# Node-row staging and write-out in the first phase: x load split, wider y_rows with a three-part store, reordered ScalarE prologue

A Trainium2 kernel in raw Bass, reviewed for correctness before it was run.

## The reference

~~~python
import numpy as np
import jax
import jax.numpy as jnp
def _softmax(x, axis=-1):
    return jax.nn.softmax(x, axis=axis)
def _gelu(x):
    return jax.nn.gelu(x, approximate=True)
def _silu(x):
    return jax.nn.silu(x)
def _sigmoid(x):
    return jax.nn.sigmoid(x)
def _layernorm(x, axis=-1, eps=1e-05):
    m = jnp.mean(x, axis=axis, keepdims=True)
    v = jnp.var(x, axis=axis, keepdims=True)
    return (x - m) / jnp.sqrt(v + eps)
def _scatter_add(tgt, idx, src, axis=0):
    return tgt.at[idx].add(src)
def _segment_sum(src, seg, n):
    return jax.ops.segment_sum(src, seg, n)
kernel_name = 'mk_gnn_resnorm_d2_gnn_r8_6657ee'
def setup_inputs(seed: int=0):
    np.random.seed(seed)
    _w = jnp.asarray
    def _rec_inputs():
        import jax
        import jax.numpy as jnp
        _gk = jax.random.key(seed)
        x = -0.000202 + 1 * jax.random.normal(jax.random.fold_in(_gk, 1), (6250, 128), jnp.float32)
        _s = jax.random.randint(jax.random.fold_in(_gk, 2), (100000,), 0, 6250, jnp.int32)
        _d = jax.random.randint(jax.random.fold_in(_gk, 3), (100000,), 0, 6250, jnp.int32)
        _loop = jnp.arange(6250, dtype=jnp.int32)
        src = jnp.concatenate([_s, _d, _loop])
        dst = jnp.concatenate([_d, _s, _loop])
        _o = jnp.argsort(dst, stable=True)
        src = src[_o]
        dst = dst[_o]
        edge_type_9 = jax.random.randint(jax.random.fold_in(_gk, 13), (206250,), 0, 9, jnp.int32)
        return (x, src, dst, edge_type_9)
    x, src, dst, edge_type_9 = _rec_inputs()
    def _L0_gnn_setup():
        import jax, jax.numpy as jnp
        import numpy as np
        NUM_EDGE_TYPES = 8
        HIDDEN = 128
        N_NODES = 6250
        N_EDGES = 75000
        def _gru_cell(x, h, W_ih, W_hh, b_ih, b_hh):
            H = h.shape[-1]
            gi = x @ W_ih.T + b_ih
            gh = h @ W_hh.T + b_hh
            i_r, i_z, i_n = (gi[:, :H], gi[:, H:2 * H], gi[:, 2 * H:])
            h_r, h_z, h_n = (gh[:, :H], gh[:, H:2 * H], gh[:, 2 * H:])
            r = jax.nn.sigmoid(i_r + h_r)
            z = jax.nn.sigmoid(i_z + h_z)
            n = jnp.tanh(i_n + r * h_n)
            return (1.0 - z) * n + z * h
        key = jax.random.key(seed)
        ks = jax.random.split(key, 10)
        H = HIDDEN
        h = jax.random.normal(ks[0], (N_NODES, H), dtype=jnp.float32)
        edge_index = jax.random.randint(ks[1], (2, N_EDGES), 0, N_NODES, dtype=jnp.int32)
        edge_type = jax.random.randint(ks[2], (N_EDGES,), 0, NUM_EDGE_TYPES + 1, dtype=jnp.int32)
        s = 1.0 / np.sqrt(H)
        W_msg = jax.random.uniform(ks[3], (H, H), jnp.float32, -s, s)
        b_msg = jax.random.uniform(ks[4], (H,), jnp.float32, -s, s)
        edge_embed = jax.random.normal(ks[5], (NUM_EDGE_TYPES + 1, H), dtype=jnp.float32)
        W_ih = jax.random.uniform(ks[6], (3 * H, H), jnp.float32, -s, s)
        W_hh = jax.random.uniform(ks[7], (3 * H, H), jnp.float32, -s, s)
        b_ih = jax.random.uniform(ks[8], (3 * H,), jnp.float32, -s, s)
        b_hh = jax.random.uniform(ks[9], (3 * H,), jnp.float32, -s, s)
        return {'h': h, 'edge_index': edge_index, 'edge_type': edge_type, 'num_nodes': N_NODES, 'W_msg': W_msg, 'b_msg': b_msg, 'edge_embed': edge_embed, 'W_ih': W_ih, 'W_hh': W_hh, 'b_ih': b_ih, 'b_hh': b_hh}
    _L0_gnn_all = _L0_gnn_setup()
    _L0_gnn_in = {k: v for k, v in _L0_gnn_all.items() if k in ('W_msg', 'b_msg', 'edge_embed', 'W_ih', 'W_hh', 'b_ih', 'b_hh')}
    del _L0_gnn_all
    def _L1_gnn_setup():
        import jax, jax.numpy as jnp
        import numpy as np
        NEG_SLOPE = 0.2
        key = jax.random.key(seed)
        k1, k2, k3, k4, k5 = jax.random.split(key, 5)
        N, D, E = (1250, 128, 80000)
        feat = jax.random.normal(k1, (N, D), dtype=jnp.float32)
        fc_weight = jax.random.normal(k2, (D, D), dtype=jnp.float32) / jnp.sqrt(jnp.float32(D))
        attn = jax.random.normal(k3, (1, 1, D), dtype=jnp.float32) * 0.1
        eps = jnp.zeros((1,), dtype=jnp.float32)
        src = jax.random.randint(k4, (E,), 0, N, dtype=jnp.int32)
        dst = jax.random.randint(k5, (E,), 0, N, dtype=jnp.int32)
        return {'feat': feat, 'fc_weight': fc_weight, 'attn': attn, 'eps': eps, 'src': src, 'dst': dst}
    _L1_gnn_all = _L1_gnn_setup()
    _L1_gnn_in = {k: v for k, v in _L1_gnn_all.items() if k in ('fc_weight', 'attn', 'eps')}
    del _L1_gnn_all
    return {'x': x, 'src': src, 'dst': dst, 'edge_type_9': edge_type_9, 'L0_gnn_W_msg': _L0_gnn_in['W_msg'], 'L0_gnn_b_msg': _L0_gnn_in['b_msg'], 'L0_gnn_edge_embed': _L0_gnn_in['edge_embed'], 'L0_gnn_W_ih': _L0_gnn_in['W_ih'], 'L0_gnn_W_hh': _L0_gnn_in['W_hh'], 'L0_gnn_b_ih': _L0_gnn_in['b_ih'], 'L0_gnn_b_hh': _L0_gnn_in['b_hh'], 'L1_gnn_fc_weight': _L1_gnn_in['fc_weight'], 'L1_gnn_attn': _L1_gnn_in['attn'], 'L1_gnn_eps': _L1_gnn_in['eps']}
def reference(x, src, dst, edge_type_9, L0_gnn_W_msg, L0_gnn_b_msg, L0_gnn_edge_embed, L0_gnn_W_ih, L0_gnn_W_hh, L0_gnn_b_ih, L0_gnn_b_hh, L1_gnn_fc_weight, L1_gnn_attn, L1_gnn_eps):
    import jax
    import jax.numpy as jnp
    def _L0_gnn_ref(h, edge_index, edge_type, num_nodes, W_msg, b_msg, edge_embed, W_ih, W_hh, b_ih, b_hh):
        import jax, jax.numpy as jnp
        import numpy as np
        NUM_EDGE_TYPES = 8
        HIDDEN = 128
        N_NODES = 6250
        N_EDGES = 75000
        def _gru_cell(x, h, W_ih, W_hh, b_ih, b_hh):
            H = h.shape[-1]
            gi = x @ W_ih.T + b_ih
            gh = h @ W_hh.T + b_hh
            i_r, i_z, i_n = (gi[:, :H], gi[:, H:2 * H], gi[:, 2 * H:])
            h_r, h_z, h_n = (gh[:, :H], gh[:, H:2 * H], gh[:, 2 * H:])
            r = jax.nn.sigmoid(i_r + h_r)
            z = jax.nn.sigmoid(i_z + h_z)
            n = jnp.tanh(i_n + r * h_n)
            return (1.0 - z) * n + z * h
        src = edge_index[0]
        dst = edge_index[1]
        src_h = h[src] @ W_msg.T + b_msg
        emb = edge_embed[jnp.clip(edge_type, 0, NUM_EDGE_TYPES)]
        msg = src_h + emb
        messages = jax.ops.segment_sum(msg, dst, num_segments=num_nodes)
        h_new = _gru_cell(messages, h[:num_nodes], W_ih, W_hh, b_ih, b_hh)
        result = jnp.zeros_like(h).at[:num_nodes].set(h_new)
        return result
    def _L1_gnn_ref(feat, fc_weight, attn, eps, src, dst):
        import jax, jax.numpy as jnp
        import numpy as np
        NEG_SLOPE = 0.2
        N = feat.shape[0]
        proj = feat @ fc_weight.T
        el = proj[src]
        er = proj[dst]
        a = attn.reshape(-1)
        e = jnp.sum(jax.nn.leaky_relu(el + er, NEG_SLOPE) * a, axis=-1)
        gate = jax.nn.sigmoid(jnp.sum(el * er, axis=-1))
        w = jax.nn.sigmoid(e * gate)
        msg = feat[src] * w[:, None]
        neigh_sum = jax.ops.segment_sum(msg, dst, num_segments=N)
        deg = jax.ops.segment_sum(jnp.ones_like(w), dst, num_segments=N)
        neigh = neigh_sum / jnp.maximum(deg, 1.0)[:, None]
        rst = (1.0 + eps[0]) * feat + neigh
        return rst
    edge_index = jnp.stack([src, dst])
    x = _layernorm(x + _L0_gnn_ref(x, edge_index, edge_type_9, 6250, L0_gnn_W_msg, L0_gnn_b_msg, L0_gnn_edge_embed, L0_gnn_W_ih, L0_gnn_W_hh, L0_gnn_b_ih, L0_gnn_b_hh), axis=-1)
    x = _layernorm(x + _L1_gnn_ref(x, L1_gnn_fc_weight, L1_gnn_attn, L1_gnn_eps, src, dst), axis=-1)
    return x
_drawn_inputs = setup_inputs
def setup_inputs(seed=0):
    import zlib
    import numpy as np
    out = dict(_drawn_inputs(seed))
    spreads = {}
    factors = {'L0_gnn_b_ih': 8.0, 'L0_gnn_b_hh': 8.0, 'L1_gnn_fc_weight': 2.898, 'L1_gnn_attn': 3.083}
    for name, (base, spread) in spreads.items():
        noise = np.random.default_rng([zlib.crc32(name.encode()), seed]).standard_normal(out[name].shape)
        drawn = base * np.exp(spread * noise) if base else spread * noise
        out[name] = jnp.asarray(drawn.astype(out[name].dtype))
    for name, factor in factors.items():
        out[name] = (out[name] * factor).astype(out[name].dtype)
    return out
~~~

## The kernel before

This version passed the check below.

Parts that the change does not touch are left out, as marked.

~~~python
from contextlib import ExitStack, contextmanager
import concourse.bass as bass
from concourse import mybir
F32 = mybir.dt.float32
F32R = mybir.dt.float32r
F16 = mybir.dt.float16
BF16 = mybir.dt.bfloat16
I32 = mybir.dt.int32
I16 = mybir.dt.int16
ALU = mybir.AluOpType
ACT = mybir.ActivationFunctionType
AX = mybir.AxisListType
RMAX = bass.bass_isa.ReduceOp.max
P = 128
CHUNK = 7
NC = 4
GROUP = CHUNK * NC
STEP = 4
NS = GROUP // STEP
EXPAND = 5
TURN = 6
HALF = 3
NODES = P
QUAD = 4
W = 6
CG = P // W
ROWS = CG * W
GB = ROWS // CG
BATCH = 7
RING = 2 * BATCH
CB = 3
GATHERED = 16
ROUND = 5
PER_ROUND = 3
LEAD = 3
PIECE_B = 4
PIECE = 512
LN_EPS = 1e-5
LEAK = 0.2
FAR = 1.0e6
def graph_layers(nc, x, src, dst, edge_type, W_msg, b_msg, edge_embed, W_ih, W_hh, b_ih, b_hh,
                 fc_weight, attn, eps, out):
    N, D = x.shape
    E = src.shape[0]
    NT = edge_embed.shape[0]
    assert D == P and W_ih.shape == (3 * D, D)
    NG = -(-E // (P * GROUP))
    TILES = NG * GROUP
    QN = QUAD * NODES
    NQ = -(-N // QN)
    NTL = NQ * QUAD
    SPANS = -(-N // P)
    NPAD = NTL * NODES
    MAXB = NG * SPANS
    KW = -(-(MAXB + 1) // P)
    GC = NG - GATHERED
    BESIDE = GATHERED - 1
    CT = GC * GROUP
    CGN = CT // CG
    NBK = -(-CT // ROWS)
    CTX = NBK * P
    LO = P - NT
    HI = -(-N // LO)
    HW = HI * W
    xf, xr = N // HI, N % HI
    LOX = xf + (xr > 0)
    PIECES = -(-HI // PIECE_B)
    HALF_P = PIECES // 2
    HALF_B = HALF_P * PIECE_B
    YW = 2 * D
    GW = YW + NT + (YW + NT) % 2
    GE = P * GROUP
    WIDE = max(NPAD, NTL * D)
    assert CT == CGN * CG and CGN % 2 == 0 and BESIDE % PER_ROUND == 0 and (2 * CG) % RING == 0 and (2 * CG) % CB == 0
    assert N + P <= NPAD + 1 and HW <= 512 and GW <= 512 and NBK <= 12 and HALF_B <= xr and LOX <= LO
    assert 4 * CTX <= NPAD and NPAD % PIECE == 0 and E >= GE and 7 * QUAD < N // NODES and CT * P <= E - E % GE
    assert (N + 1) * 2473 < 2 ** 24 and all((n + 1) * 2473 >> 17 == n // HI for n in range(N))
    rows = nc.dram_tensor("rows", [NPAD, 2 * D], F32).ap()
    parts = nc.dram_tensor("parts", [NPAD, 3 * D], BF16).ap()
    first_of = nc.dram_tensor("first_of", [1, P * KW], I32).ap()
    column_of = nc.dram_tensor("column_of", [1, P * KW], I32).ap()
    edge_of = nc.dram_tensor("edge_of", [1, P * KW], I32).ap()
    first_row = nc.dram_tensor("first_row", [1, P * KW], F32).ap()
    dst_rows = nc.dram_tensor("dst_rows", [P, TILES], F32).ap()
    NBT = -(-TILES // P)
    dst_row = nc.dram_tensor("dst_row", [1, NBT * P * P], I16).ap()
    y_rows = nc.dram_tensor("y_rows", [LOX * HI, YW], F32).ap()
    dst_left = nc.dram_tensor("dst_left", [TILES, P], F32).ap()
    with ExitStack() as whole:
        def sb(name, shape, dt, ctx=whole):
            return ctx.enter_context(nc.sbuf_tensor(name, shape, dt))
        def psum(name, shape, dt, ctx):
            return ctx.enter_context(nc.psum_tensor(name, shape, dt))
        def sem(name):
            return whole.enter_context(nc.semaphore(name))
        sums = sb("sums", [P, NPAD], F32)
        bodies_i = sb("bodies_i", [P, 1], I32)
        trips_i = sb("trips_i", [P, 1], I32)
        skip_i = sb("skip_i", [P, 1], I32)
        rest_i = sb("rest_i", [P, 1], I32)
        iota_f = sb("iota_f", [P, P], F32)
        ident = sb("ident", [P, P], F32)
# ... lines 103 to 118 left out
        scaled = sem("scaled")
        y_out = sem("y_out")
        left_out = sem("left_out")
        dst_out = sem("dst_out")
        tables_out = sem("tables_out")
        types_in = sem("types_in")
        @contextmanager
        def every_body(eng):
# ... lines 127 to 139 left out
        iota_h = sb("iota_h", [P, P], F16, layer0)
        y_parts = sb("y_parts", [P, HI, YW], F32R, layer0)
        first_k = sb("first_k", [P, KW], F32, layer0)
        first_ki = sb("first_ki", [P, KW], I32, layer0)
# ... lines 144 to 148 left out
        with ExitStack() as ph:
            tiles_i = sb("tiles_i", [P, 3, NBK, P], I32, ph)
            dst_t = sb("dst_t", [P, TILES], F32, ph)
            coded = sb("coded", [P, max(4 * CTX, 2 * KW * NG)], F32, ph)
            stage = sb("stage", [P, HI, D], F32, ph)
            x_t = sb("x_t", [P, 2, PIECE_B * P], F32, ph)
            y_t = sb("y_t", [P, 2, PIECE_B * P], F32, ph)
            t_parts = sb("t_parts", [NT, YW], F32R, ph)
            def wide(where, i):
                return where[0:ROWS, i * CTX:(i + 1) * CTX].rearrange("p (b e) -> p b e", e=P)
            scaled_i, high_i = wide(coded, 0).bitcast(I32), wide(coded, 1).bitcast(I32)
            low_f, near = wide(coded, 2), wide(coded, 3)
            rest_f = wide(coded, 0)
            code_0, away, good, code = (wide(sums, i) for i in range(4))
# ... lines 163 to 197 left out
            x_ps = w_ps[:].rearrange("p (u i) f -> p u (i f)", u=2)
            y_ps = psum("y_ps", [P, 2, PIECE_B, D], F32, ph)
            small_ps = psum("small_ps", [P, 512], F32, ph)
            tiles_set = sem("tiles_set")
# ... lines 202 to 204 left out
            stage_set = sem("stage_set")
            stage_in = [sem(f"stage_in{i}") for i in range(2)]
            weights_in = sem("weights_in")
            small_in = sem("small_in")
# ... lines 209 to 221 left out
            head_summed = sem("head_summed")
            coding = sem("coding")
            low_done = sem("low_done")
            nearing = sem("nearing")
            code_done = sem("code_done")
# ... lines 227 to 231 left out
            hi_cut = sem("hi_cut")
            lo_cut = sem("lo_cut")
            tables_done = sem("tables_done")
            prep = sem("prep")
# ... lines 236 to 243 left out
            bf, br = CT // ROWS, CT % ROWS
            half_b = [(0, HALF_B), (HALF_B, HI)]
            CODE_AT, KIND_AT = 2, 4
            def in_banks(b):
                return t_ps[:, b // 4, b % 4 * ROWS:(b % 4 + 1) * ROWS]
            def blocks_of(k):
                return k * PIECE_B, min((k + 1) * PIECE_B, HI)
            with nc.Block() as block:
                @block.sync
                def _(sp):
                    sp.wait_ge(tiles_set, 1)
                    for j, edges in ((1, dst), (0, src), (2, edge_type)):
                        sp.dma_start(tiles_i[0:ROWS, j, 0:bf, :],
                                     edges[0:bf * ROWS * P].rearrange("(b p e) -> p b e", p=ROWS, e=P)
                                     ).then_inc(tiles_in[j], 16)
                        if br:
                            sp.dma_start(tiles_i[0:br, j, bf, :],
                                         edges[bf * ROWS * P:CT * P].rearrange("(p e) -> p e", e=P)
                                         ).then_inc(tiles_in[j], 16)
                    def load_x(i):
                        b0, b1 = half_b[i]
                        sp.dma_start(stage[0:xf, b0:b1, :],
                                     x[0:xf * HI, :].rearrange("(p b) f -> p b f", b=HI)[:, b0:b1, :]
                                     ).then_inc(stage_in[i], 16)
                        if xr:
                            sp.dma_start(stage[xf:xf + 1, b0:min(b1, xr), :],
                                         x[xf * HI + b0:xf * HI + min(b1, xr), :].rearrange("(p b) f -> p b f", p=1)
                                         ).then_inc(stage_in[i], 16)
                    sp.wait_ge(stage_set, 1)
                    load_x(0)
                    sp.wait_ge(pads_done, 1)
                    sp.dma_start(dst_i[:, 0:full * GROUP].rearrange("p (g j) -> p g j", j=GROUP),
                                 dst[0:full * GE].rearrange("(g p j) -> p g j", p=P, j=GROUP)).then_inc(targets_in, 16)
                    at, p0 = full * GE, skip_p
                    if skip_l:
                        sp.dma_start(dst_i[p0:p0 + 1, full * GROUP + skip_l:TILES],
                                     dst[at:at + GROUP - skip_l].rearrange("(p j) -> p j", p=1)
                                     ).then_inc(targets_in, 16)
                        at, p0 = at + GROUP - skip_l, p0 + 1
                    if p0 < P:
                        sp.dma_start(dst_i[p0:P, full * GROUP:TILES], dst[at:E].rearrange("(p j) -> p j", j=GROUP)
                                     ).then_inc(targets_in, 16)
                    load_x(1)
                    sp.wait_ge(t_done, 2)
                    sp.dma_start(y_parts[LO:P, :, :].bitcast(F32),
                                 t_parts[:].bitcast(F32).unsqueeze(1).to_broadcast([NT, HI, YW])).then_inc(types_in, 16)
                    sp.wait_ge(left_done, 1)
                    sp.dma_start(dst_left[0:bf * ROWS, :].rearrange("(b p) e -> p b e", p=ROWS),
                                 left_f[:, 0:bf, :]).then_inc(left_out, 16)
                    if br:
                        sp.dma_start(dst_left[bf * ROWS:CT, :], left_f[0:br, bf, :]).then_inc(left_out, 16)
                    sp.wait_ge(dst_done, 1)
                    sp.dma_start(dst_left[CT:TILES, :].rearrange("t e -> (t e)").rearrange("(g p j) -> p g j", p=P,
                                                                                       j=GROUP),
                                 dst_t[:, CT:TILES].rearrange("p (g j) -> p g j", j=GROUP)).then_inc(left_out, 16)
                    sp.dma_start(dst_rows, dst_t[:]).then_inc(dst_out, 16)
                    sp.wait_ge(lo_cut, HALF_P)
                    sp.dma_start(y_rows.rearrange("(p b) f -> p b f", b=HI)[:, 0:HALF_B, :],
                                 y_parts[0:LOX, 0:HALF_B, :].bitcast(F32)).then_inc(y_out, 16)
                @block.gpsimd
                def _(pool):
                    pool.memset(stage[96:P, :, :], 0.0).then_inc(stage_set, 1)
                    pool.wait_ge(stage_set, 1)
                    pool.memset(ident[:], 0.0).then_inc(zeroed, 1)
                    pool.memset(head_of[:], 0.0).then_inc(zeroed, 1)
                    pool.memset(spread_of[:], 0.0).then_inc(zeroed, 1)
                    pool.wait_ge(zeroed, 3)
                    pool.affine_select(out=ident[:], in_=ident[:], compare_op=ALU.not_equal, fill=1.0, base=0,
                                       pattern=[[-1, P]], channel_multiplier=1).then_inc(select_done, 1)
                    pool.affine_select(out=head_of[:], in_=head_of[:], compare_op=ALU.not_equal, fill=1.0, base=0,
                                       pattern=[[-CG, GB], [0, CG]], channel_multiplier=1).then_inc(heads_done, 1)
                    pool.affine_select(out=spread_of[:], in_=spread_of[:], compare_op=ALU.not_equal, fill=1.0,
                                       base=0, pattern=[[-CG, GB], [-1, CG], [0, W]], channel_multiplier=1
                                       ).then_inc(heads_done, 1)
# ... lines 318 to 324 left out
                def _(act):
# ... lines 326 to 339 left out
                    def copy_table(j):
# ... lines 341 to 343 left out
                        if rest:
                            act.copy(tab[:, j, whole_banks * 4 * ROWS:NBK * ROWS], t_ps[:, whole_banks, 0:rest])
                        act.copy(tab[:, j, 0:whole_banks * 4 * ROWS].rearrange("p (b c) -> p b c", b=whole_banks),
                                 t_ps[:, 0:whole_banks, 0:4 * ROWS]).then_inc(turned_out, 1)
                    def copy_x(k):
                        b0, b1 = blocks_of(k)
                        act.wait_ge(x_turned, k + 1)
                        if k >= 2:
                            act.wait_ge(yt_made, k - 1)
                        act.copy(x_t[:, k % 2, 0:(b1 - b0) * P], x_ps[:, k % 2, 0:(b1 - b0) * P]).then_inc(x_copied, 1)
                    def copy_yt(k):
                        b0, b1 = blocks_of(k)
                        act.wait_ge(yt_made, k + 1)
                        if k >= 2:
                            act.wait_ge(y_made, k - 1)
                        act.copy(y_t[:, k % 2, 0:(b1 - b0) * P], x_ps[:, k % 2, 0:(b1 - b0) * P]).then_inc(yt_copied, 1)
                    def cut_high(k):
                        b0, b1 = blocks_of(k)
                        act.wait_ge(y_made, k + 1)
                        act.copy(y_parts[0:LO, b0:b1, 0:D], y_ps[0:LO, k % 2, 0:b1 - b0, :]).then_inc(hi_cut, 1)
                    act.wait_ge(w_turned, 8)
                    act.copy(wT[:, 0:4, :], w_ps[:, 0:4, :]).then_inc(w_copied, 1)
                    act.copy(wT[:, 4:8, :], w_ps[:, 4:8, :]).then_inc(w_copied, 1)
                    act.wait_ge(coding, 2)
                    act.copy(low_f, high_i).then_inc(low_done, 1)
                    copy_table(0)
                    for k in range(PIECES + 2):
                        if k < PIECES:
                            copy_x(k)
                        if 1 <= k <= PIECES:
                            copy_yt(k - 1)
                        if k >= 2:
                            cut_high(k - 2)
                        if k == CODE_AT:
                            copy_table(1)
                        if k == KIND_AT:
                            copy_table(2)
                @block.tensor
                def _(pe):
                    def turn(what):
# ... lines 384 to 392 left out
                    pe.matmul(small_ps[0:ROWS, 0:NBK], head_of[0:ROWS, :, :].rearrange("p g t -> p (g t)"),
                              base_f[0:ROWS, :], start=True, stop=True).then_inc(head_summed, 1)
                    pe.matmul(small_ps[0:1, 128:128 + NBK * GB], ones[0:ROWS, :],
                              heads[0:ROWS, :, :].rearrange("p b g -> p (b g)"), start=True, stop=True
                              ).then_inc(head_summed, 1)
                    pe.wait_ge(low_done, 1)
                    turn(low_f)
                    pe.wait_ge(base_done, 4)
                    for g in range(GB):
                        mm = pe.matmul(small_ps[0:ROWS, 256 + g * NBK:256 + (g + 1) * NBK],
                                       spread_of[0:ROWS, g, :, :].rearrange("p t d -> p (t d)"),
                                       from_head[0:ROWS, :], start=True, stop=True)
                    mm.then_inc(head_summed, 1)
                    def turn_x(k):
                        b0, b1 = blocks_of(k)
                        pe.wait_ge(stage_in[int(k >= HALF_P)], 16 * (1 + (xr > 0)))
                        if k >= 2:
                            pe.wait_ge(yt_copied, k - 1)
                        for b in range(b0, b1):
                            t = pe.transpose(x_ps[:, k % 2, (b - b0) * P:(b - b0 + 1) * P], stage[:, b, :], ident[:])
                        t.then_inc(x_turned, 1)
                    def make_yt(k):
                        b0, b1 = blocks_of(k)
                        pe.wait_ge(x_copied, k + 1)
                        pe.matmul(x_ps[:, k % 2, 0:(b1 - b0) * P], wT[:, 0, :], x_t[:, k % 2, 0:(b1 - b0) * P],
                                  start=True, stop=True).then_inc(yt_made, 1)
                    def make_y(k):
                        b0, b1 = blocks_of(k)
                        pe.wait_ge(yt_copied, k + 1)
                        if k >= 2:
                            pe.wait_ge(lo_cut, k - 1)
                        for i in range(b1 - b0):
                            t = pe.transpose(y_ps[:, k % 2, i, :], y_t[:, k % 2, i * P:(i + 1) * P], ident[:])
                        t.then_inc(y_made, 1)
                    pe.wait_ge(w_copied, 2)
                    for k in range(PIECES + 2):
                        if k < PIECES:
                            turn_x(k)
                        if 1 <= k <= PIECES:
                            make_yt(k - 1)
                        if k >= 2:
# ... lines 434 to 443 left out
                def _(dve):
                    def cut_low(k):
                        b0, b1 = blocks_of(k)
                        dve.wait_ge(hi_cut, k + 1)
                        dve.tensor_tensor(y_parts[0:LO, b0:b1, D:YW], y_ps[0:LO, k % 2, 0:b1 - b0, :],
                                          y_parts[0:LO, b0:b1, 0:D].bitcast(F32), ALU.subtract).then_inc(lo_cut, 1)
                    last = slice(full * GROUP, TILES)
                    dve.memset(tiles_i[:, :, NBK - 1, :], 0).then_inc(tiles_set, 1)
# ... lines 452 to 466 left out
                    dve.wait_ge(tiles_in[0], whole_tile)
                    dve.tensor_scalar(scaled_i, src_w, 1.0, 2473.0, ALU.add, ALU.mult).then_inc(coding, 1)
                    dve.wait_ge(coding, 1)
                    dve.tensor_single_scalar(high_i, scaled_i, 17, ALU.arith_shift_right).then_inc(coding, 1)
                    dve.wait_ge(coding, 2)
                    dve.scalar_tensor_tensor(out=rest_f, in0=high_i, scalar=-float(HI), in1=src_w,
                                             op0=ALU.mult, op1=ALU.add).then_inc(coding, 1)
                    dve.wait_ge(coding, 3)
                    dve.wait_ge(low_done, 1)
                    dve.wait_ge(tiles_in[2], whole_tile)
                    dve.tensor_scalar(kind_f, tiles_i[0:ROWS, 2, :, :], 0.0, float(NT - 1), ALU.max, ALU.min
# ... lines 478 to 504 left out
                    dve.wait_ge(t_cut, 1)
                    dve.tensor_tensor(t_parts[:, D:YW], table[:], t_parts[:, 0:D].bitcast(F32), ALU.subtract
                                      ).then_inc(t_done, 1)
                    dve.wait_ge(head_summed, 2)
                    dve.tensor_tensor(from_head[0:ROWS, :], base_f[0:ROWS, :], small_ps[0:ROWS, 0:NBK], ALU.subtract
                                      ).then_inc(base_done, 1)
                    dve.tensor_copy(base_i[:].rearrange("o b g -> o (b g)"), small_ps[0:1, 128:128 + NBK * GB]
                                    ).then_inc(base_done, 1)
                    dve.wait_ge(coding, 3)
                    dve.wait_ge(nearing, 1)
                    dve.scalar_tensor_tensor(out=code_0, in0=rest_f, scalar=float(W), in1=near,
                                             op0=ALU.mult, op1=ALU.add).then_inc(coding, 1)
                    dve.wait_ge(base_done, 3)
                    dve.tensor_tensor(away, near, from_head[0:ROWS, :].unsqueeze(2).to_broadcast(shape), ALU.add
                                      ).then_inc(coding, 1)
                    dve.tensor_scalar(good, near, float(W), None, ALU.is_lt).then_inc(coding, 1)
                    dve.wait_ge(coding, 6)
                    dve.scalar_tensor_tensor(out=good, in0=near, scalar=0.0, in1=good, op0=ALU.is_ge, op1=ALU.mult
                                             ).then_inc(coding, 1)
                    dve.wait_ge(coding, 7)
                    dve.scalar_tensor_tensor(out=good, in0=away, scalar=float(P), in1=good, op0=ALU.is_lt,
                                             op1=ALU.mult).then_inc(coding, 1)
                    dve.wait_ge(coding, 8)
                    dve.scalar_tensor_tensor(out=good, in0=away, scalar=0.0, in1=good, op0=ALU.is_ge, op1=ALU.mult
                                             ).then_inc(coding, 1)
                    dve.wait_ge(coding, 9)
                    dve.scalar_tensor_tensor(out=code, in0=code_0, scalar=1.0, in1=good, op0=ALU.add, op1=ALU.mult
                                             ).then_inc(code_done, 1)
                    dve.tensor_reduce(least[0:ROWS, :], good, AX.XY, ALU.min).then_inc(coding, 1)
                    dve.wait_ge(code_done, 1)
                    dve.scalar_tensor_tensor(out=left_f, in0=good, scalar=FAR, in1=dst_w, op0=ALU.mult, op1=ALU.add
# ... lines 536 to 547 left out
                    dve.tensor_reduce(ext[:, 0:NG], dst_t[:].rearrange("p (g j) -> p g j", j=GROUP),
                                      AX.X, ALU.min).then_inc(ext_done, 1)
                    dve.wait_ge(coding, 10)
                    dve.tensor_scalar(ext[0:ROWS, 2 * NG:2 * NG + 1], least[0:ROWS, :], -1.0, 1.0,
                                      ALU.mult, ALU.add)
# ... lines 553 to 618 left out
                    dve.scalar_tensor_tensor(out=first_k[:], in0=last_past[:], scalar=FAR, in1=first_k[:],
                                             op0=ALU.mult, op1=ALU.add).then_inc(tables_done, 1)
                    for k in range(6, PIECES):
                        cut_low(k)
        with layer0 as ph:
            got = sb("got0", [P, NC, CHUNK, GW], F32R, ph)
            cols_sb = sb("cols", [P, 2, HI, ROWS], F32R, ph)
            left = sb("left", [P, RING, P], BF16, ph)
            right = sb("right", [P, RING, HW], BF16, ph)
            now = sb("now", [P, 2, 3, CG], F32, ph)
            turned_s = sb("turned_s", [P, 2, YW], F32, ph)
            place = sb("place", [P, 2, P], F32, ph)
            c_ps = psum("c_ps", [P, CB, 512], F32, ph)
# ... lines 632 to 666 left out
            PAIRS = CGN // 2
            POST, BLOCKS = 5, 2
            ROUNDS = BESIDE // PER_ROUND
            SPACE = 2 * CG * ROUND // PER_ROUND
            TILE_AT = {SPACE * u + 5 + (SPACE - 6) * n // GROUP: (u, n) for u in range(PER_ROUND) for n in range(GROUP)}
            HOT_AT = {SPACE * u + 1 + SPACE // NC * c: (u, c) for u in range(PER_ROUND) for c in range(NC)}
            BEGIN_AT = {SPACE * u: u for u in range(PER_ROUND)}
            TYPES_AT = {SPACE * u + 2: u - 1 for u in range(PER_ROUND)}
            POST_AT = {SPACE * u + 7: u - 1 for u in range(PER_ROUND)}
            ADD_AT = {SPACE * u + SPACE // 2: u - 1 for u in range(PER_ROUND)}
            DRAIN_AT = {SPACE * u + SPACE - 1: u for u in range(PER_ROUND)}
# ... lines 678 to 680 left out
            def every_left(eng):
                trips = eng.value_load(trips_i[0:1, 0:1], min_val=1, max_val=2 * MAXB)
                with eng.Fori(0, trips) as k:
                    yield k
            @contextmanager
            def every_rest(eng):
                trips = eng.value_load(rest_i[0:1, 0:1], min_val=1, max_val=2 * MAXB)
                with eng.Fori(0, trips) as k:
                    yield k
            with nc.Block() as block:
                @block.sync
                def _(sp):
                    for to, table_k in ((first_of, first_ki), (column_of, column_ki), (edge_of, edge_ki),
                                        (first_row, first_k)):
                        sp.dma_start(to.rearrange("o (p w) -> (o p) w", w=KW), table_k[:]).then_inc(tables_out, 16)
                    sp.dma_start(y_rows.rearrange("(p b) f -> p b f", b=HI)[:, HALF_B:HI, :],
                                 y_parts[0:LOX, HALF_B:HI, :].bitcast(F32)).then_inc(y_out, 16)
                    sp.wait_ge(left_out, 16 * (2 + (CT % ROWS > 0)))
                    sp.wait_ge(dst_out, 16)
                    sp.wait_ge(tables_out, 64)
                    body, bodies, tmp = (sp.alloc_register(f"{name}_left") for name in ("body", "bodies", "tmp"))
                    sp.reg_mov(body, sp.value_load(skip_i[0:1, 0:1], min_val=1, max_val=MAXB))
                    sp.reg_mov(bodies, sp.value_load(bodies_i[0:1, 0:1], min_val=1, max_val=MAXB))
                    with every_left(sp) as k:
                        at_body = sp.snap(body, min_val=0, max_val=P * KW - 1)
                        col = column(sp, at_body)
                        at_edge = edges_at(sp, at_body)
                        def load_idx(c):
                            sp.wait_ge(summed, NC * k + c + 1)
                            sp.sem_inc(begun, 1)
                            sp.dma_start(idx[:, c, :], of_body(src, at_edge, c * CHUNK, CHUNK)
                                         ).then_inc(idx_in[c], 16)
# ... lines 713 to 719 left out
                        sp.dma_start(first_now[:], first_row[:, bass.ds(at_body, 1)].to_broadcast([P, 1])
                                     ).then_inc(body_in, 16)
                        sp.dma_start(at_now[0:1, 0:1], first_of[:, bass.ds(at_body, 1)]).then_inc(body_in, 16)
                        load_idx(NC - 1)
                        sp.reg_alu(body, body, 1, op=ALU.add)
                        sp.reg_alu(tmp, body, bodies, op=ALU.is_lt)
                        sp.reg_alu(body, body, tmp, op=ALU.mult)
                @block.gpsimd
                def _(pool):
                    pool.wait_ge(left_out, 16 * (2 + (CT % ROWS > 0)))
                    pool.wait_ge(dst_out, 16)
                    for at in range(0, NPAD, PIECE):
                        pool.memset(sums[:, at:at + PIECE], 0.0).then_inc(zeroed0, 1)
                    pool.memset(got[:, :, :, YW + NT:GW].bitcast(F32), 0.0).then_inc(zeroed0, 1)
                    pool.wait_ge(zeroed0, NPAD // PIECE + 2)
                    pool.wait_ge(y_out, 32)
                    with every_left(pool) as k:
                        for c in range(NC):
                            pool.wait_ge(idx_in[c], 16 * k + 16)
                            pool.sem_inc(begun, 1)
                            for i in range(CHUNK):
                                pool.indirect_dma_start(
                                    got[:, c, i, 0:YW].bitcast(F32), None, y_rows,
                                    bass.IndirectOffsetOnAxis(ap=idx[:, c, i:i + 1], axis=0)
                                ).then_inc(gathered[c], 16)
                @block.vector
                def _(dve):
                    def columns_of(g, h):
                        dve.tensor_copy(now[:, h, :, :], tab[:, :, bass.ds(CG * g, CG)]).then_inc(now_done, 1)
                    def add_group(g, at):
                        dve.wait_ge(posted, g + 3)
# ... lines 751 to 768 left out
                    def make_hot(j, c):
# ... lines 770 to 772 left out
                        dve.tensor_tensor(
                            got[:, c, :, YW:YW + NT],
                            type_now[:, c * CHUNK:(c + 1) * CHUNK].unsqueeze(2).to_broadcast([P, CHUNK, NT]),
                            iota_f[:, 0:NT].unsqueeze(1).to_broadcast([P, CHUNK, NT]), ALU.is_equal)
# ... lines 777 to 793 left out
                    def g_first_added(k, h):
                        return isinstance(k, int) and k == 1 and h == 0
                    def make_pair(k, first, p=None, r=None):
                        for h in range(2):
# ... lines 798 to 862 left out
                def _(act):
                    def copy_sums(g, h):
                        act.wait_ge(applied, g + 1)
                        act.wait_ge(posted, g + 1)
                        act.copy(turned_s[0:ROWS, h, :], span_ps[0:ROWS, h, 0:YW]).then_inc(s_copied, 1)
                    def drain(j):
                        act.wait_ge(summed, NC * j + NC + NC)
                        act.wait_ge(body_posted, j + 2)
                        act.copy(body_s[:], sum_ps[:, 0:GW]).then_inc(drained, 1)
                    def copy_types(j):
                        act.wait_ge(types_turned, j + 2)
                        act.wait_ge(body_posted, j + 2)
                        act.copy(types_s[:], body_ps[0:NT, P:2 * P]).then_inc(types_copied, 1)
                    def copy_pair(k, first, p=None, r=None):
                        for h in range(2):
                            g = 2 * k + h
                            for t in range(CG):
                                n = 2 * CG * k + CG * h + t
                                act.wait_ge(counted, n + 1)
                                if t == 0 and not first:
                                    act.wait_ge(applied, g - 1)
                                act.copy(cols_sb[:, h, :, t * W:(t + 1) * W],
                                         c_ps[:, (CG * h + t) % CB, 0:HW].rearrange("p (h d) -> p h d", d=W)
                                         ).then_inc(c_copied, 1)
# ... lines 887 to 910 left out
                def _(pe):
                    def apply(g, h, b0, b1):
                        for b in range(b0, b1):
                            mm = pe.matmul(span_ps[0:ROWS, h, 0:YW], cols_sb[:, h, b, :], y_parts[:, b, :],
                                           start=(b == 0), stop=(b == HI - 1))
                            if b == HI - 1:
                                mm.then_inc(applied, 1)
                    def ready(g):
# ... lines 919 to 939 left out
                    def turn_types(j):
                        pe.wait_ge(drained, j + 2)
                        pe.wait_ge(types_copied, j + 2)
                        pe.wait_ge(body_added, j + 2)
                        pe.matmul(body_ps[0:NT, P:2 * P], body_s[:, YW:YW + NT], ident[:],
                                  start=True, stop=True).then_inc(types_turned, 1)
                    def post_body(j):
# ... lines 947 to 979 left out
                    pe.sem_inc(body_posted, 1)
                    pe.wait_ge(types_in, 16)
                    count_pair(0, True)
                    for k in range(1, LEAD):
# ... lines 984 to 1001 left out
        with ExitStack() as ph:
# ... lines 1003 to 1031 left out
            with nc.Block() as block:
# ... lines 1033 to 1089 left out
                def _(act):
# ... lines 1091 to 1094 left out
                    def copy_x(q):
                        act.wait_ge(xt_done, q + 1)
                        act.copy(work[:, cols_of(q)], x_ps[:, q % 2, :]).then_inc(xt_copied, 1)
                    copy_x(0)
                    for q in range(NQ):
# ... lines 1100 to 1164 left out
        with ExitStack() as ph:
# ... lines 1166 to 1185 left out
            with nc.Block() as block:
# ... lines 1187 to 1236 left out
                def _(act):
                    act.sem_inc(f_copied, 2)
                    act.sem_inc(p_copied, 2)
                    def copy_quad(h, b):
                        q = h * 2 + b
                        act.wait_ge(f_turned, q + 1)
                        act.wait_ge(p_done, q + 1)
                        act.copy(f_s[:, b, :], f_ps[:, b, 0:QN]).then_inc(f_copied, 1)
                        act.wait_ge(p_done, q + 3)
                        act.copy(proj[:, bass.ds(q * QUAD, QUAD), :], p_ps[:, b, :, :])
                        act.copy(split[:, bass.ds(q * QUAD, QUAD), 0, :], p_ps[:, b, :, :]).then_inc(p_copied, 1)
                    each_quad(act, copy_quad)
                @block.gpsimd
# ... lines 1250 to 1270 left out
        with ExitStack() as ph:
# ... lines 1272 to 1327 left out
            LATE = 2
            half_of = ((0, HALF), (HALF, NS - HALF))
            with nc.Block() as block:
# ... lines 1331 to 1392 left out
                def _(pool):
                    with every_body(pool) as k:
                        for c in range(NS):
                            if c in (0, HALF):
                                pool.wait_ge(idx_in[int(c > 0)], 16 * k + 16)
                                pool.sem_inc(begun, 1)
                            pool.wait_ge(summed, NS * k + c + 1)
# ... lines 1400 to 1520 left out
                def _(act):
                    def match(c, k):
                        m = NS * k + c
                        act.wait_ge(dst_in[int(c >= HALF)], 16 * k + 16)
                        act.wait_ge(less_done, k + 1)
                        act.wait_ge(hot_done, m + 1)
# ... lines 1527 to 1543 left out
                    for c in range(TURN):
                        act.wait_ge(dst_in[int(c >= HALF)], 16)
                        act.wait_ge(less_done, 1)
                        act.wait_ge(hot_done, c + 1)
# ... lines 1548 to 1620 left out
        with ExitStack() as ph:
# ... lines 1622 to 1635 left out
            LAST = NQ - 1
# ... lines 1637 to 1712 left out
_INS = ['x', 'src', 'dst', 'edge_type_9', 'L0_gnn_W_msg', 'L0_gnn_b_msg', 'L0_gnn_edge_embed', 'L0_gnn_W_ih',
        'L0_gnn_W_hh', 'L0_gnn_b_ih', 'L0_gnn_b_hh', 'L1_gnn_fc_weight', 'L1_gnn_attn', 'L1_gnn_eps']
def kernel(**inputs):
# ... lines 1716 to 1721 left out
    for name in _INS:
        a = _np.ascontiguousarray(inputs[name])
        arrays[f"in_{name}_dram"] = a
        args.append(nc.dram_tensor(f"in_{name}_dram", a.shape, _mybir.dt.from_np(a.dtype), kind="ExternalInput").ap())
    out = nc.dram_tensor("out_0_dram", inputs['x'].shape, _mybir.dt.float32, kind="ExternalOutput").ap()
# ... lines 1727 to 1730 left out
~~~

## The change

The change moves more of the preparation traffic off the critical path before the first gather. Each half of x is loaded as a 112-partition DMA plus a small remainder, so that the bulk spreads over all sixteen DMA engines. `y_rows` grows to 128 partitions of `HI` rows, so that its stores also span all partitions. A second `y_rows` store is issued in the first block once eleven pieces are cut, leaving only the last nine blocks for the next block. ScalarE makes `low_f` before it copies the turned weights, so that PE and VectorE get it sooner.

~~~diff
--- before.py
+++ after.py
@@ -62,12 +62,15 @@
     LO = P - NT
     HI = -(-N // LO)
     HW = HI * W
     xf, xr = N // HI, N % HI
+    xe = xf // 16 * 16
     LOX = xf + (xr > 0)
     PIECES = -(-HI // PIECE_B)
     HALF_P = PIECES // 2
     HALF_B = HALF_P * PIECE_B
+    LATE_P = PIECES - 3
+    LATE_B = LATE_P * PIECE_B
     YW = 2 * D
     GW = YW + NT + (YW + NT) % 2
     GE = P * GROUP
     WIDE = max(NPAD, NTL * D)
@@ -83,9 +86,9 @@
     first_row = nc.dram_tensor("first_row", [1, P * KW], F32).ap()
     dst_rows = nc.dram_tensor("dst_rows", [P, TILES], F32).ap()
     NBT = -(-TILES // P)
     dst_row = nc.dram_tensor("dst_row", [1, NBT * P * P], I16).ap()
-    y_rows = nc.dram_tensor("y_rows", [LOX * HI, YW], F32).ap()
+    y_rows = nc.dram_tensor("y_rows", [P * HI, YW], F32).ap()
     dst_left = nc.dram_tensor("dst_left", [TILES, P], F32).ap()
     with ExitStack() as whole:
         def sb(name, shape, dt, ctx=whole):
             return ctx.enter_context(nc.sbuf_tensor(name, shape, dt))
@@ -261,11 +264,12 @@
                                          edges[bf * ROWS * P:CT * P].rearrange("(p e) -> p e", e=P)
                                          ).then_inc(tiles_in[j], 16)
                     def load_x(i):
                         b0, b1 = half_b[i]
-                        sp.dma_start(stage[0:xf, b0:b1, :],
-                                     x[0:xf * HI, :].rearrange("(p b) f -> p b f", b=HI)[:, b0:b1, :]
-                                     ).then_inc(stage_in[i], 16)
+                        for p0, p1 in ((0, xe), (xe, xf)):
+                            sp.dma_start(stage[p0:p1, b0:b1, :],
+                                         x[p0 * HI:p1 * HI, :].rearrange("(p b) f -> p b f", b=HI)[:, b0:b1, :]
+                                         ).then_inc(stage_in[i], 16)
                         if xr:
                             sp.dma_start(stage[xf:xf + 1, b0:min(b1, xr), :],
                                          x[xf * HI + b0:xf * HI + min(b1, xr), :].rearrange("(p b) f -> p b f", p=1)
                                          ).then_inc(stage_in[i], 16)
@@ -296,11 +300,15 @@
                     sp.dma_start(dst_left[CT:TILES, :].rearrange("t e -> (t e)").rearrange("(g p j) -> p g j", p=P,
                                                                                        j=GROUP),
                                  dst_t[:, CT:TILES].rearrange("p (g j) -> p g j", j=GROUP)).then_inc(left_out, 16)
                     sp.dma_start(dst_rows, dst_t[:]).then_inc(dst_out, 16)
+                    sp.wait_ge(types_in, 16)
                     sp.wait_ge(lo_cut, HALF_P)
                     sp.dma_start(y_rows.rearrange("(p b) f -> p b f", b=HI)[:, 0:HALF_B, :],
-                                 y_parts[0:LOX, 0:HALF_B, :].bitcast(F32)).then_inc(y_out, 16)
+                                 y_parts[:, 0:HALF_B, :].bitcast(F32)).then_inc(y_out, 16)
+                    sp.wait_ge(lo_cut, LATE_P)
+                    sp.dma_start(y_rows.rearrange("(p b) f -> p b f", b=HI)[:, HALF_B:LATE_B, :],
+                                 y_parts[:, HALF_B:LATE_B, :].bitcast(F32)).then_inc(y_out, 16)
                 @block.gpsimd
                 def _(pool):
                     pool.memset(stage[96:P, :, :], 0.0).then_inc(stage_set, 1)
                     pool.wait_ge(stage_set, 1)
@@ -360,13 +368,13 @@
                     def cut_high(k):
                         b0, b1 = blocks_of(k)
                         act.wait_ge(y_made, k + 1)
                         act.copy(y_parts[0:LO, b0:b1, 0:D], y_ps[0:LO, k % 2, 0:b1 - b0, :]).then_inc(hi_cut, 1)
+                    act.wait_ge(coding, 2)
+                    act.copy(low_f, high_i).then_inc(low_done, 1)
                     act.wait_ge(w_turned, 8)
                     act.copy(wT[:, 0:4, :], w_ps[:, 0:4, :]).then_inc(w_copied, 1)
                     act.copy(wT[:, 4:8, :], w_ps[:, 4:8, :]).then_inc(w_copied, 1)
-                    act.wait_ge(coding, 2)
-                    act.copy(low_f, high_i).then_inc(low_done, 1)
                     copy_table(0)
                     for k in range(PIECES + 2):
                         if k < PIECES:
                             copy_x(k)
@@ -404,9 +412,9 @@
                                        from_head[0:ROWS, :], start=True, stop=True)
                     mm.then_inc(head_summed, 1)
                     def turn_x(k):
                         b0, b1 = blocks_of(k)
-                        pe.wait_ge(stage_in[int(k >= HALF_P)], 16 * (1 + (xr > 0)))
+                        pe.wait_ge(stage_in[int(k >= HALF_P)], 16 * (2 + (xr > 0)))
                         if k >= 2:
                             pe.wait_ge(yt_copied, k - 1)
                         for b in range(b0, b1):
                             t = pe.transpose(x_ps[:, k % 2, (b - b0) * P:(b - b0 + 1) * P], stage[:, b, :], ident[:])
@@ -692,10 +700,10 @@
                 def _(sp):
                     for to, table_k in ((first_of, first_ki), (column_of, column_ki), (edge_of, edge_ki),
                                         (first_row, first_k)):
                         sp.dma_start(to.rearrange("o (p w) -> (o p) w", w=KW), table_k[:]).then_inc(tables_out, 16)
-                    sp.dma_start(y_rows.rearrange("(p b) f -> p b f", b=HI)[:, HALF_B:HI, :],
-                                 y_parts[0:LOX, HALF_B:HI, :].bitcast(F32)).then_inc(y_out, 16)
+                    sp.dma_start(y_rows.rearrange("(p b) f -> p b f", b=HI)[:, LATE_B:HI, :],
+                                 y_parts[:, LATE_B:HI, :].bitcast(F32)).then_inc(y_out, 16)
                     sp.wait_ge(left_out, 16 * (2 + (CT % ROWS > 0)))
                     sp.wait_ge(dst_out, 16)
                     sp.wait_ge(tables_out, 64)
                     body, bodies, tmp = (sp.alloc_register(f"{name}_left") for name in ("body", "bodies", "tmp"))
@@ -731,9 +739,9 @@
                     for at in range(0, NPAD, PIECE):
                         pool.memset(sums[:, at:at + PIECE], 0.0).then_inc(zeroed0, 1)
                     pool.memset(got[:, :, :, YW + NT:GW].bitcast(F32), 0.0).then_inc(zeroed0, 1)
                     pool.wait_ge(zeroed0, NPAD // PIECE + 2)
-                    pool.wait_ge(y_out, 32)
+                    pool.wait_ge(y_out, 48)
                     with every_left(pool) as k:
                         for c in range(NC):
                             pool.wait_ge(idx_in[c], 16 * k + 16)
                             pool.sem_inc(begun, 1)
~~~

## The check

The check is the build for the chip, then a run in the instruction-level simulator with its race detector on. The run must end, and the outputs must be finite and agree with the reference within bounds. The ways it can end:

A. it passes
B. a data race: two accesses to the same memory (SBUF, PSUM or DRAM) that nothing orders, a PSUM bank conflict among them
C. a semaphore race: a wait that different increments can meet, or an increment or clear that is not ordered with a wait and can change what the wait sees
D. deadlock or hang: instructions wait on each other for ever, whether the build finds the cycle, the simulator stops, or the run times out
E. NaN or inf turns up in an output or on the way
F. wrong values: finite, but they differ from the reference by more than the check allows
G. a read of memory that was never written or still holds another tile's data, or an access out of bounds
H. the build refuses the kernel: no space, an operand or instruction that the hardware rules do not allow, or a check of the builder such as low-precision accumulation
I. the chip stops the program with an error

## The review, before the run

Constants: N=6250, NT=9, LO=119, HI=53, xf=117, xr=49, xe=112, LOX=118, PIECES=14, HALF_P=7, HALF_B=28, LATE_P=11, LATE_B=44.

**y_parts read by the wider stores.** The stores now read all 128 partitions, so every partition must be written and ordered.
- Partitions 0..118 come from `cut_high` and `cut_low` on `[0:LO, b0:b1]`. Partition 118 holds no node, but `pool.memset(stage[96:P, :, :], 0.0)` zeroes its input, so its y is defined.
- Row 117 has x in blocks 0..48 and the same zeros in 49..52.
- Partitions 119..127 come from the broadcast of `t_parts`, issued after `sp.wait_ge(t_done, 2)`. The new `sp.wait_ge(types_in, 16)` stands before the first store, so this DMA has landed. Without it the store would race.

**lo_cut thresholds.** `cut_low(k)` runs in order on VectorE, each one after `hi_cut, k + 1`.
- A count of 7 covers blocks 0..27, and 11 covers 28..43. The early stores read exactly these ranges.
- Later cuts write blocks 44..52 only, disjoint from both stores in flight.
- The last store, `LATE_B:HI`, is in the next block, where the old code already relied on the block boundary for late pieces.

**y_out.** There are three stores of 16 each, and `pool.wait_ge(y_out, 48)` is the full total, so no partial mixture of completions can meet it. The ranges 0..27, 28..43 and 44..52 tile HI without overlap in DRAM. Node n still lies at row (n//53)·53 + n%53 = n. Gather indices stay below 6250 of 6784 rows.

**stage_in.** Each half issues two DMAs plus the remainder row, 48 in all. `16 * (2 + (xr > 0))` is 48. Partitions [0,112), [112,117) and 117 are disjoint. The x rows are 0..5935, 5936..6200 and 6201 onward. All follow `stage_set`. Neither slice is empty.

**SP progress.** The two added waits, `types_in` and `lo_cut` 11, come at the tail of SP's program in that block. Nothing later from SP in the block is needed by VectorE, ScalarE or PE to reach 11 cuts. The types DMA is issued earlier by SP itself. No cycle.

**ScalarE reorder.** ScalarE now waits for `coding` 2 before `w_turned` 8.
- `coding` 2 needs VectorE and `tiles_in[0]`. The shown VectorE code waits on `low_done`, `t_cut` and `head_summed` only after it.
- The shown PE code after the head sums has no weight transposes, so those come before PE's `low_done` wait and do not need `low_f`. PE takes `w_copied` only before the x loop.
- VectorE replaces `scaled_i` with `rest_f` but leaves `high_i` alone until ScalarE has read it; `kind_f` follows `low_done`.

**PSUM.** PE may now turn `low_f` into `t_ps` while ScalarE still copies `w_ps`. By shape `w_ps` takes two banks, `y_ps` two and `small_ps` one. `t_ps` is indexed over three, which fills the eight as separate tensors. `x_ps` aliases `w_ps`, and `pe.wait_ge(w_copied, 2)` still guards its first write.

**Shapes, dtypes, numerics.** The F32R views are still bitcast to F32 for DMA, and the arithmetic is unchanged. A 5-partition DMA uses fewer engines but still delivers 16, as the Trainium skill's DMA page explains for HWDGE.

**Least trusted place.** The reorder deserves the least trust, because the early lines of PE, ScalarE and VectorE are left out. A hidden VectorE wait on `w_copied` before `coding` 2 would hang. A weight buffer placed in the third quarter of `coded` would race with `low_f`. Nothing shown suggests either.

Chances: A 88%, B 4%, C 1%, D 3%, E 0.5%, F 1%, G 1.5%, H 0.7%, I 0.3%.

Forecast: A

## The result

The version passed the check. It also gave the right result on a Trainium2 chip.

## Which parts matter

Each of these was run through the same check:

- the change without its part at lines 265 to 302 (from `sp.dma_start(stage[0:xf, b0:b1, :],`) of the kernel before: was refused by the build ("AssertionError: in_.size() = 845824, out.size() = 917504 in_.shape = (118, 28, 256), out.shape = (128, 28, 256) /   line 1730, in kernel: graph_layers(nc, *args, out) /   line 255, in graph_layers: @block.sync")
- the change without its part at lines 367 to 408 (from `act.wait_ge(coding, 2)`) of the kernel before: failed with a data race ("RaceCondition: Single-core race (core 0) / WRITE(coded) without proper synchronization with prior op WRITE(coded) which is Activation instruction #11, but this WRITE is only synchronized with Activation instructions through #0. / Prior Instruction I-119 : ACT TensorCopy wait:S[coding]>=2 out=[dt.float32@coded_set+2560:[[5120, 126], [1, 1280]]] in=[dt.int32@coded_set+1280:[[5120, 126], [1, 1280]]]  update:S[low_done]++1")
- the change without its part at lines 696 to 735 (from `sp.dma_start(y_rows.rearrange("(p b) f -> p b f", b=HI)[:, HALF_B:HI, `) of the kernel before: was refused by the build ("AssertionError: in_.size() = 755200, out.size() = 819200 in_.shape = (118, 25, 256), out.shape = (128, 25, 256) /   line 1735, in kernel: graph_layers(nc, *args, out) /   line 699, in graph_layers: @block.sync")

## Why

The constants are N = 6250, LO = 119, HI = 53, xf = 117, xr = 49, xe = 112, LOX = 118. PIECES is 14, HALF_B is 28 and LATE_B is 44.

**One new low_f copy, one old one removed.** The new lines put `act.copy(low_f, high_i).then_inc(low_done, 1)` ahead of the `w_turned` wait, and the old pair is deleted. VectorE and PE both wait for `low_done` 1, which the first raise meets, so a second copy would not be waited for.

The run without lines 367 to 408 bears on this. Line 367 of the kernel before is the old `act.wait_ge(coding, 2)`, so leaving the part out puts the deleted pair back. The inserted pair belongs before line 364, outside that range.

The most likely reading is that the run copied `low_f` twice. The first copy satisfies `dve.wait_ge(low_done, 1)`, and the second rewrites the same bytes later. The tool names a copy at `coded_set+2560`, which is quarter 2 of `coded` counted from 0, with CTX = 1280, so it is `low_f`. A later write is "only synchronized with Activation instructions through #0". The kernel before has the old order alone and passed. The writer that raced is not printed.

**Width of the y stores.** `y_rows` now has P * HI rows, and the stores do not slice its partition dimension, so each must read all 128 partitions. Two runs show the two sides must change together. With `y_parts[0:LOX, ...]` kept, the build refused 118 × 28 × 256 = 845824 against 917504, and 118 × 25 × 256 = 755200 against 819200.

**Contents of the added partitions.**
- Partition 118 is computed from a row zeroed by `pool.memset(stage[96:P, :, :], 0.0)`, and the cuts write `[0:LO]`.
- Partitions 119 to 127 come from the `t_parts` broadcast. `sp.wait_ge(types_in, 16)` makes that DMA land before the first wide store. Without the wait, the store could read bytes still being written (not run).
- Gather indices stay below 6250 of 6784 rows, so the extra rows are never fetched.

**Partial stores.** `lo_cut` 7 covers blocks 0 to 27, and 11 covers 28 to 43. Later cuts write only blocks 44 to 52. The third store is in the next block, where the old code also stored pieces cut late. The three ranges tile HI.

`pool.wait_ge(y_out, 48)` is the sum of three stores of 16. At 32 the wait could be met with a store still in flight (not run).

**x load.** Each half raises `stage_in` three times: partitions 0 to 111, 112 to 116, and row 117. `16 * (2 + (xr > 0))` is 48. At 32 PE could transpose `stage` while a load is in flight (not run alone).

**What is not settled.** The run without lines 367 to 408 also restored the `stage_in` threshold of 32, yet the report names only `coded`. It does not show whether that threshold alone would fail. No run isolates the `types_in` wait or the 48 on `y_out`, or keeps the old ScalarE order alone beside the new loads and stores.

## On a chip

The version gave the right result on a Trainium2 chip, so its values were confirmed there as well as in the simulator. One correct run cannot exercise every DMA timing: the Trainium skill's page "DMA: Bandwidth & Descriptors" says only the full completion count means the data has landed, and here that rests on the code's waits of 48 on `stage_in` and `y_out` and of 16 on `types_in`. Nothing shown measures whether the change saves time.

## The review in hindsight

The forecast was right. What decided it was counting each semaphore against its new total: 48 on `stage_in`, 48 on `y_out`, and 7 and 11 on `lo_cut`. The review also established who writes every partition that the wider store reads. It tied partitions 119 to 127 to the new `types_in` wait and partition 118 to the memset of `stage`.

One gap is small but real. Under the ScalarE reorder, the review checked for a cycle and for early reuse of `high_i`. It did not say that the move leaves exactly one `low_done` increment and one write of `low_f`. The run without lines 367 to 408 is best read as the case where that no longer holds. The diff shows both the insertion and the deletion, so the check was available. The review also named the reorder as the place deserving least trust, and the one ordering fault among the runs fell there.

## What to carry to other kernels

When an instruction that raises a semaphore is moved, check that the old copy is gone. If both stay, the first one meets a wait for 1, and the second can write the buffer after its readers and later writers have moved on. When one DMA is split into several, add up the increments again and wait for the full total, because the Trainium skill's DMA page says an intermediate count does not tell which bytes have landed. Check too that no later DMA that is not ordered with that wait can raise the same semaphore and change what the wait sees. When a DRAM tensor is widened, check the shape of every store into it, and name the writer and the wait for each partition newly read.
